# Layer-0 sparse attention: mask and source term combined on the GpSimd engine, arrival waits for gathered rows moved there, softmax link counts renumbered

A Trainium2 kernel in raw Bass, reviewed for correctness before it was run.

## The reference

~~~python
import numpy as np
import jax
import jax.numpy as jnp
def _softmax(x, axis=-1):
    return jax.nn.softmax(x, axis=axis)
def _gelu(x):
    return jax.nn.gelu(x, approximate=True)
def _silu(x):
    return jax.nn.silu(x)
def _sigmoid(x):
    return jax.nn.sigmoid(x)
def _layernorm(x, axis=-1, eps=1e-5):
    m = jnp.mean(x, axis=axis, keepdims=True)
    v = jnp.var(x, axis=axis, keepdims=True)
    return (x - m) / jnp.sqrt(v + eps)
def _scatter_add(tgt, idx, src, axis=0):
    return tgt.at[idx].add(src)
def _segment_sum(src, seg, n):
    return jax.ops.segment_sum(src, seg, n)
kernel_name = 'mk_adj_preln_d2_adj_512_18b143'
def setup_inputs(seed: int = 0):
    np.random.seed(seed)
    _w = jnp.asarray
    def _rec_inputs():
        import jax
        import jax.numpy as jnp
        _gk = jax.random.key(seed)
        x = -0.0005207 + 1.001 * jax.random.normal(jax.random.fold_in(_gk, 1), (4096, 512), jnp.float32)
        _a = jax.random.bernoulli(jax.random.fold_in(_gk, 2), 0.00195312, (4096, 4096))
        adj = _a.astype(jnp.int32)
        return x, adj
    x, adj = _rec_inputs()
    def _L0_gnn_setup():
        import jax, jax.numpy as jnp
        import numpy as np
        ALPHA = 0.2
        NEG_FILL = -9000000000000000.0
        key = jax.random.key(seed)
        k1, k2, k3, k4 = jax.random.split(key, 4)
        N, D, H, F = (4096, 512, 8, 64)
        h = jax.random.normal(k1, (N, D), dtype=jnp.float32)
        adj = jax.random.randint(k2, (N, N), 0, 2, dtype=jnp.int32)
        W = jax.random.normal(k3, (H, D, F), dtype=jnp.float32) * (1.0 / np.sqrt(D))
        a = jax.random.normal(k4, (H, 2 * F), dtype=jnp.float32) * 0.1
        return {'h': h, 'adj': adj, 'W': W, 'a': a}
    _L0_gnn_all = _L0_gnn_setup()
    _L0_gnn_in = {k: v for k, v in _L0_gnn_all.items() if k in ('W', 'a', )}
    del _L0_gnn_all
    def _L1_gnn_setup():
        import jax, jax.numpy as jnp
        import numpy as np
        HEAD_SIZE = 8
        QK_DIM = 512
        V_DIM = 512
        N = 4096
        ATT_DIM = QK_DIM // HEAD_SIZE
        SCALE = ATT_DIM ** (-0.5)
        NEG_FILL = jnp.float32(-9000000000000000.0)
        key = jax.random.key(seed)
        k1, k2, k3, k4 = jax.random.split(key, 4)
        x1 = jax.random.normal(k1, (N, QK_DIM), dtype=jnp.float32)
        x2 = jax.random.normal(k2, (N, QK_DIM), dtype=jnp.float32)
        v = jax.random.normal(k3, (N, V_DIM), dtype=jnp.float32)
        adj = jax.random.randint(k4, (N, N), 0, 2, dtype=jnp.int32)
        return {'x1': x1, 'x2': x2, 'v': v, 'adj': adj}
    _L1_gnn_all = _L1_gnn_setup()
    _L1_gnn_in = {k: v for k, v in _L1_gnn_all.items() if k in ('x2', 'v', )}
    del _L1_gnn_all
    return {
        "x": x,
        "adj": adj,
        "L0_gnn_W": _L0_gnn_in["W"],
        "L0_gnn_a": _L0_gnn_in["a"],
        "L1_gnn_x2": _L1_gnn_in["x2"],
        "L1_gnn_v": _L1_gnn_in["v"],
    }
def reference(x, adj, L0_gnn_W, L0_gnn_a, L1_gnn_x2, L1_gnn_v):
    import jax
    import jax.numpy as jnp
    def _L0_gnn_ref(h, adj, W, a):
        import jax, jax.numpy as jnp
        import numpy as np
        ALPHA = 0.2
        NEG_FILL = -9000000000000000.0
        H, D, F = W.shape
        N = h.shape[0]
        hp = jnp.einsum('nd,hdf->hnf', h, W)
        a_src, a_dst = (a[:, :F], a[:, F:])
        f_src = jnp.einsum('hnf,hf->hn', hp, a_src)
        f_dst = jnp.einsum('hnf,hf->hn', hp, a_dst)
        e = jax.nn.leaky_relu(f_src[:, :, None] + f_dst[:, None, :], ALPHA)
        e = jnp.where(adj[None] > 0, e, NEG_FILL)
        att = jax.nn.softmax(e, axis=-1)
        out = jnp.einsum('hij,hjf->hif', att, hp)
        out = jnp.transpose(out, (1, 0, 2)).reshape(N, H * F)
        return jax.nn.elu(out)
    def _L1_gnn_ref(x1, x2, v, adj):
        import jax, jax.numpy as jnp
        import numpy as np
        HEAD_SIZE = 8
        QK_DIM = 512
        V_DIM = 512
        N = 4096
        ATT_DIM = QK_DIM // HEAD_SIZE
        SCALE = ATT_DIM ** (-0.5)
        NEG_FILL = jnp.float32(-9000000000000000.0)
        n = x1.shape[0]
        q = x1.reshape(n, HEAD_SIZE, -1).transpose(1, 0, 2) * SCALE
        k = x2.reshape(n, HEAD_SIZE, -1).transpose(1, 0, 2)
        vv = v.reshape(n, HEAD_SIZE, -1).transpose(1, 0, 2)
        scores = jnp.einsum('hnd,hmd->hnm', q, k)
        scores = jnp.where(adj > 0, scores, NEG_FILL)
        attn = jax.nn.softmax(scores, axis=-1)
        out = jnp.einsum('hnm,hmd->hnd', attn, vv)
        return out.transpose(1, 0, 2).reshape(n, -1)
    h = jnp.maximum(_layernorm(x, axis=-1), 0.0)
    x = x + _L0_gnn_ref(h, adj, L0_gnn_W, L0_gnn_a)
    h = jnp.maximum(_layernorm(x, axis=-1), 0.0)
    x = x + _L1_gnn_ref(h, L1_gnn_x2, L1_gnn_v, adj)
    return x
_drawn_inputs = setup_inputs
def setup_inputs(seed=0):
    import zlib
    import numpy as np
    out = dict(_drawn_inputs(seed))
    spreads = {}
    factors = {}
    for name, (base, spread) in spreads.items():
        noise = np.random.default_rng([zlib.crc32(name.encode()), seed]).standard_normal(out[name].shape)
        drawn = base * np.exp(spread * noise) if base else spread * noise
        out[name] = jnp.asarray(drawn.astype(out[name].dtype))
    for name, factor in factors.items():
        out[name] = (out[name] * factor).astype(out[name].dtype)
    return out
~~~

## The kernel before

This version passed the check below.

Parts that the change does not touch are left out, as marked.

~~~python
from contextlib import ExitStack
import concourse.bass as bass
from concourse import mybir
FP32 = mybir.dt.float32
BF16 = mybir.dt.bfloat16
I32 = mybir.dt.int32
U32 = mybir.dt.uint32
ALU = mybir.AluOpType
ACT = mybir.ActivationFunctionType
AX = mybir.AxisListType
P = 128
N = 4096
D = 512
H = 8
F = D // H
T = N // P
ROW = D + H
BLK = 512
NB = N // BLK
SCALE = float(F) ** -0.5
ALPHA = 0.2
EPS = 1e-5
BIG = 3.0e38
SEG = 512
NS = N // SEG
TOP = 8
S = 24
SLOT_COUNTS = (4, 2, 2, 2, 2, 4, 4, 4)
CHUNKS = [(sum(SLOT_COUNTS[:c]), m) for c, m in enumerate(SLOT_COUNTS)]
TWIN = 4
AIDED = (3, 2)
LN_EXP_SET = 6
NO_NODE = 2 * N
REC = 36
R_COUNT, R_ROW, R_FSRC = S, S + 1, S + 4
NDEG = S + 1
NEG_FILL = -9.0e15
def hold(engine, tally, sem, value):
    engine.wait_ge(sem, value)
    engine.sem_inc(tally, 1)
# ... lines 41 to 43 left out
def when(engine, sem, value):
    if not isinstance(value, int) or value > 0:
        engine.wait_ge(sem, value)
def hold_when(engine, tally, sem, value):
    if not isinstance(value, int) or value > 0:
        hold(engine, tally, sem, value)
def graph_layers(nc, x, adj, kv, w, a, eye, before, seg_base, degrees, row_index, tile_key, out):
    table = nc.dram_tensor("projected", (N, ROW), FP32).ap()
    records = nc.dram_tensor("records", (N, REC), I32).ap()
# ... lines 53 to 59 left out
    with ctx:
        def sb(name, shape, dt=FP32):
            return ctx.enter_context(nc.sbuf_tensor(name, shape, dt))
        def sem(name):
            return ctx.enter_context(nc.semaphore(name))
        psum = ctx.enter_context(nc.psum_tensor("psum", [P, 8, BLK], FP32))
# ... lines 66 to 77 left out
        with ExitStack() as slots:
            g0 = slots.enter_context(nc.sbuf_tensor("g0", [P, S + TWIN, ROW], FP32))
            gkv = slots.enter_context(nc.sbuf_tensor("gkv", [P, S + TWIN, 2, D], FP32))
# ... lines 81 to 85 left out
def project_and_scan(nc, x_t, adj_t, v_t, table_t, w, a, eye, seg_base_in, bank, ident, eps_c, f_src,
                     found, mean_hp, mean_v, held):
    with ExitStack() as own:
        def sb(name, shape, dt=FP32):
            return own.enter_context(nc.sbuf_tensor(name, shape, dt))
        mine = []
        def sem(name):
            mine.append(nc.alloc_semaphore(name))
            return mine[-1]
        ND = D // P
# ... lines 96 to 145 left out
        NCONST = 4
        LINKS = 2 + 2 * S // TOP - 1
        with nc.Block() as block:
# ... lines 149 to 166 left out
            def _(pool):
# ... lines 168 to 170 left out
                def keep(k, p):
                    pool.wait_ge(compact, LINKS * (k + 1))
                    pool.tensor_copy(found[:, k, 0:S], first[:, p, :]).then_inc(first_kept, 1)
                    hold(pool, held["pool"], hp_copied, k + 1)
# ... lines 175 to 185 left out
            def _(dve):
# ... lines 187 to 193 left out
                for c in range(ND):
                    for s in range(2):
# ... lines 196 to 202 left out
                        dve.tensor_reduce(wa[:, c, D + s * H:D + (s + 1) * H],
                                          wprod[:].rearrange("p (h f) -> p h f", h=H),
                                          AX.X, ALU.add).then_inc(wa_done, 1)
                def statistics(k, p, half):
                    dve.wait_ge(x_in[p], 16 * half + 16)
                    dve.bn_stats(st[:, p, :], xb[:, p, :]).then_inc(stats, 1)
                    yield
# ... lines 210 to 214 left out
                def shortlist(k, p):
                    dve.wait_ge(scanned, k + 1)
                    dve.tensor_tensor(rest[:, p, :], nth[:, p, :], base[:], ALU.add).then_inc(compact, 1)
                    yield
                    dve.wait_ge(compact, LINKS * k + 1)
                    dve.scalar_tensor_tensor(key[:, p, :], nth[:, p, :], float(SEG), rest[:, p, :],
                                             ALU.is_lt, ALU.mult).then_inc(compact, 1)
                    yield
                    hold_when(dve, held["dve"], first_kept, k - 1)
                    for r in range(S // TOP):
# ... lines 225 to 229 left out
                        if r + 1 < S // TOP:
                            hold(dve, held["dve"], compact, LINKS * k + 3 + 2 * r)
                            dve.match_replace(dst[:, p, :], got, src[:, p, :], 0.0).then_inc(compact, 1)
                            yield
                def scan(k, p, half, beside):
                    hold(dve, held["dve"], mask_done, k + 1)
                    for s in range(NS):
# ... lines 237 to 241 left out
                    for steps in beside:
                        for _ in steps:
                            pass
                def tile(k, p, half):
                    beside = [statistics(k, p, half)]
                    if not isinstance(k, int) or k:
# ... lines 248 to 261 left out
            def _(act):
                load_exp_and_ln(nc, act)
                act.wait_ge(sets, 6)
                def masks(k, p, half):
                    act.wait_ge(adj_in[p], 16 * half + 16)
                    when(act, scanned, k - 1)
                    act.activation(mask[:, p, :, 0:SEG], adjb[:, p, :].rearrange("p (s n) -> p s n", s=NS),
                                   ACT.Relu, accum_out=found[:, k, S:S + 1]).then_inc(mask_done, 1)
                def normalise(k, p):
                    act.wait_ge(stats, 3 * k + 3)
                    act.activation(lnv[:, p, :], mv[:, p, 1:2], ACT.Ln, bias=eps_c[:]).then_inc(ln_chain, 1)
                    act.wait_ge(ln_chain, 3 * k + 1)
                    act.activation(rstd[:, p, :], lnv[:, p, :], ACT.Exp, scale=-0.5).then_inc(ln_chain, 1)
# ... lines 275 to 319 left out
            def _(pe):
# ... lines 321 to 323 left out
                pe.matmul(ps_m[:, 0:2 * ND], zero[:], zero[:, 0:2 * ND], start=True, stop=False)
                def tile(k, p, half):
                    pe.wait_ge(h_done, k + 1)
                    when(pe, hT_done, k - 1)
                    for c in range(ND):
                        last = pe.transpose(ps_t[p][:, c * P:(c + 1) * P], hb[:, p, c * P:(c + 1) * P], ident[:])
                    last.then_inc(tr_done, 1)
                    pe.wait_ge(v_in[p], 16 * half + 16)
                    for c in range(ND):
                        pe.matmul(ps_m[:, c:c + 1], hb[:, p, c * P:(c + 1) * P], share[:],
# ... lines 334 to 365 left out
def sort_rows(nc, records, before_in, degrees_in, row_index, tile_key, bank, f_src, found, flagged, n_flagged,
              g0, gkv):
    with ExitStack() as own:
        def sb(name, shape, dt=FP32):
            return own.enter_context(nc.sbuf_tensor(name, shape, dt))
        def sem(name):
            return own.enter_context(nc.semaphore(name))
# ... lines 373 to 393 left out
        HALF = NDEG * T // 2
# ... lines 395 to 401 left out
        with nc.Block() as block:
            @block.sync
            def _(sp):
                sp.dma_start(before_f[:], before_in).then_inc(in_, 16)
                sp.dma_start(deg[:].rearrange("p a t -> p (a t)"),
                             degrees_in.to_broadcast((P, NDEG * T))).then_inc(in_, 16)
                sp.dma_start(keys[:], tile_key.to_broadcast((P, T))).then_inc(in_, 16)
                sp.dma_start(row_of[:], row_index).then_inc(in_, 16)
            @block.vector
            def _(dve):
# ... lines 412 to 449 left out
                for r in range(T // TOP):
                    link(dve.max(fl[:, r * TOP:(r + 1) * TOP], fk[:, r % 2, :]))
                    if r + 1 < T // TOP:
                        link(dve.match_replace(fk[:, (r + 1) % 2, :], fl[:, r * TOP:(r + 1) * TOP],
                                               fk[:, r % 2, :], 0.0))
                dve.tensor_scalar(flagged[:], fl[0:1, :], -1.0, 0.0, ALU.add, ALU.max)
                dve.memset(gkv[:, :, 0, :], 0.0)
            @block.scalar
            def _(act):
                act.wait_ge(sets, 2)
                act.activation(gkv[:, :, 1, :], nil[:, None, 0:D].to_broadcast((P, S + TWIN, D)), ACT.Copy)
                act.activation(g0[:], nil[:, None, 0:ROW].to_broadcast((P, S + TWIN, ROW)), ACT.Copy)
            @block.tensor
            def _(pe):
# ... lines 464 to 471 left out
            def _(pool):
                pool.wait_ge(rank_done, 1)
                for t in range(T):
                    pool.indirect_dma_start(records, bass.IndirectOffsetOnAxis(rank[:, t:t + 1], 0),
                                            rec[:, t, :], None).then_inc(scattered, 16)
                pool.wait_ge(scattered, 16 * T)
def sparse_layers(nc, x, kv, table, records, out, psum, ident, eps_c, found, mean_hp, mean_v, held, g0, gkv):
    with ExitStack() as own:
        def sb(name, shape, dt=FP32):
            return own.enter_context(nc.sbuf_tensor(name, shape, dt))
        def sem(name):
            return own.enter_context(nc.semaphore(name))
        NCH = len(CHUNKS)
        HALF_S = S // 2
        srt = sb("srt", [P, T, REC], I32)
        srt_f = srt[:, :, R_FSRC:REC].bitcast(FP32)
        fill = found[:, :, 0:S]
        some = found[:, :, S:S + 1]
        none = sb("none", [P, T, 1])
# ... lines 491 to 495 left out
        h1 = sb("h1", [P, 1, D])
        y = sb("y", [P, 2, D])
        em = sb("em", [P, D])
        sc = [sb(f"sc{layer}", [P, S, H]) for layer in range(2)]
        pr = [sb(f"pr{layer}", [P, S, H]) for layer in range(2)]
        al = [sb(f"al{layer}", [P, S, H]) for layer in range(2)]
        top = [sb(f"top{layer}", [P, H]) for layer in range(2)]
        den = [sb(f"den{layer}", [P, H]) for layer in range(2)]
        rden = [sb(f"rden{layer}", [P, H]) for layer in range(2)]
        diag = sb("diag", [P, 2, P])
        st = sb("st3", [P, 6])
        mv = sb("mv3", [P, 2])
        negm = sb("negm3", [P, 1])
        lnv = sb("lnv3", [P, 1])
        rstd = sb("rstd3", [P, 1])
        nbias = sb("nbias3", [P, 1])
        acc0 = [psum[:, p, :] for p in range(2)]
        acc1 = [psum[:, 2 + p, :] for p in range(2)]
        PART = 2
        qk = [psum[:, 4 + PART * r:4 + PART * (r + 1), :] for r in range(2)]
        qk_act = sb("qk_act", [P, PART, D])
        srt_in = sem("srt_in")
        cleared = sem("cleared")
        told = sem("told")
        sc_more = sem("sc_more")
        idx_done = sem("idx_done")
        idx1_done = sem("idx1_done")
        idx_out_done = sem("idx_out_done")
        xs_in = sem("xs_in")
        g0_in = [[sem(f"g0_in{c}_{p}") for p in range(2 if s0 < TWIN else 1)] for c, (s0, _) in enumerate(CHUNKS)]
        g0_weighted = [sem(f"g0_weighted{c}") for c in range(NCH)]
        g0_free = [sem(f"g0_free{c}") for c in range(NCH)]
        kv_in = [[sem(f"kv_in{c}_{p}") for p in range(2 if s0 < TWIN else 1)] for c, (s0, _) in enumerate(CHUNKS)]
        aid_ready = sem("aid_ready")
        aid_summed = sem("aid_summed")
        aid_weighted = [sem(f"aid_weighted{layer}") for layer in range(2)]
        qk_done = [sem(f"qk_done{c}") for c in range(NCH)]
        v_weighted = [sem(f"v_weighted{c}") for c in range(NCH)]
        kv_free = [sem(f"kv_free{c}") for c in range(NCH)]
        soft = [sem(f"soft{layer}") for layer in range(2)]
        exp_done = [sem(f"exp_done{layer}") for layer in range(2)]
        LINKS = (9, 6)
        diag_done = sem("diag_done")
        acc0_done = sem("acc0_done")
        acc1_done = sem("acc1_done")
        neg_done = sem("neg_done")
        em_done = sem("em_done")
        fin = sem("fin")
        ln_chain = sem("ln_chain3")
        h1_done = sem("h1_done")
        y_done = sem("y_done")
        out_stored = [sem(f"out_stored{p}") for p in range(2)]
        def slots(engine, k):
            return engine.value_load(srt[0:1, k, R_COUNT:R_COUNT + 1], min_val=0, max_val=S)
        def over_chunks(engine, n, work, start=0, stop=S):
            with ExitStack() as nest:
                for c, (s0, m) in enumerate(CHUNKS):
                    if start <= s0 < stop:
                        if c:
                            nest.enter_context(engine.If(n > s0))
                        work(c, s0, m)
        def place(s, p):
            return s + p * TWIN if s < TWIN else s + TWIN
        def tiles(engine, step):
            for k in range(2):
                step(k, k, 0)
            with engine.Fori(1, T // 2 - 1) as i:
                for p in range(2):
                    step(i * 2 + p, p, i)
            step(T - 2, 0, T // 2 - 1, last=True)
        with nc.Block() as block:
            @block.sync
            def _(sp):
                sp.dma_start(srt[:], records.rearrange("(t p) r -> p t r", p=P)).then_inc(srt_in, 16)
            @block.gpsimd
            def _(pool):
                pool.wait_ge(srt_in, 16)
                def fetch0(k, p):
                    hold_when(pool, held["pool"], h1_done, k - 1)
                    pool.tensor_copy(idx0[:, p, :], srt[:, k, 0:S + 2]).then_inc(idx_done, 1)
                    n = slots(pool, k)
                    hold(pool, held["pool"], idx_done, k + 1)
                    def gather(c, s0, m):
                        hold_when(pool, held["pool"], g0_free[c], k - 1 if s0 < TWIN else k)
                        for s in range(s0, s0 + m):
                            pool.indirect_dma_start(g0[:, place(s, p), :], None, table,
                                                    bass.IndirectOffsetOnAxis(idx0[:, p, s:s + 1], 0),
                                                    bounds_check=N - 1, oob_is_err=False
                                                    ).then_inc(g0_in[c][p if s0 < TWIN else 0], 16)
                    over_chunks(pool, n, gather)
                    hold_when(pool, held["pool"], h1_done, k)
                    pool.indirect_dma_start(xs[:], None, x,
                                            bass.IndirectOffsetOnAxis(idx0[:, p, R_ROW:R_ROW + 1], 0)
                                            ).then_inc(xs_in, 16)
                def fetch1(k, p, n, **part):
                    def gather(c, s0, m):
                        hold_when(pool, held["pool"], kv_free[c], k - 1 if s0 < TWIN else k)
                        for s in range(s0, s0 + m):
                            pool.indirect_dma_start(
                                gkv[:, place(s, p), :, :].rearrange("p k d -> p (k d)"), None, kv,
                                bass.IndirectOffsetOnAxis(idx1[:, p, s:s + 1], 0),
                                bounds_check=N - 1, oob_is_err=False
                                ).then_inc(kv_in[c][p if s0 < TWIN else 0], 16)
                    over_chunks(pool, n, gather, **part)
                def first1(k, p):
                    hold_when(pool, held["pool"], exp_done[1], k - 1)
                    pool.tensor_copy(idx1[:, p, :], srt[:, k, 0:S]).then_inc(idx1_done, 1)
                    hold(pool, held["pool"], idx1_done, k + 1)
                    fetch1(k, p, slots(pool, k), stop=TWIN)
                def rest1(k, p):
                    fetch1(k, p, slots(pool, k), start=TWIN)
                def store(k, p):
                    hold(pool, held["pool"], y_done, k + 1)
                    pool.tensor_copy(idx_out[:, p, :], srt[:, k, R_ROW:R_ROW + 1]).then_inc(idx_out_done, 1)
                    hold(pool, held["pool"], idx_out_done, k + 1)
                    pool.indirect_dma_start(out, bass.IndirectOffsetOnAxis(idx_out[:, p, :], 0),
                                            y[:, p, :], None).then_inc(out_stored[p], 16)
                def step(k, p, half, last=False):
                    first1(k + 1, 1 - p)
                    if not last:
                        fetch0(k + 2, p)
                    if not isinstance(k, int) or k:
                        store(k - 1, 1 - p)
                    rest1(k + 1, 1 - p)
                fetch0(0, 0)
                first1(0, 0)
                rest1(0, 0)
                fetch0(1, 1)
                tiles(pool, step)
                store(T - 2, 0)
                store(T - 1, 1)
                for p in range(2):
                    pool.wait_ge(out_stored[p], 16 * T // 2)
            @block.vector
            def _(dve):
                for layer in range(2):
                    dve.memset(sc[layer][:], 0.0).then_inc(cleared, 1)
                dve.wait_ge(cleared, 2)
                hold(dve, held["dve"], srt_in, 16)
                dve.tensor_scalar(fill, srt[:, :, 0:S], float(N), NEG_FILL, ALU.is_ge, ALU.mult).then_inc(told, 1)
                dve.tensor_scalar(some, srt[:, :, R_COUNT:R_COUNT + 1], 0.0, None, ALU.is_gt).then_inc(told, 1)
                dve.tensor_scalar(none[:], srt[:, :, R_COUNT:R_COUNT + 1], 0.0, None, ALU.is_equal
                                  ).then_inc(told, 1)
                dve.wait_ge(told, 3)
                def of(t, k):
                    return t[:, k:k + 1] if isinstance(k, int) else t[:, bass.ds(k, 1)]
                def by_head(t):
                    return t[:].rearrange("p s h -> p h s")
                def over_slots(t):
                    return t[:, None, :].to_broadcast((P, S, H))
                def query_keys(k, p, half, n):
                    dve.wait_ge(h1_done, k + 1)
                    def work(c, s0, m):
                        if s0 < TWIN:
                            dve.wait_ge(kv_in[c][p], (half + 1) * (16 * m))
                        else:
                            dve.wait_ge(kv_in[c][0], (k + 1) * (16 * m))
                        aided = PART if c == 0 else 0
                        if aided:
                            dve.tensor_tensor(qk_act[:], gkv[:, place(s0, p):place(s0, p) + PART, 0, :],
                                              h1[:].to_broadcast((P, PART, D)), ALU.mult).then_inc(aid_ready, 1)
                        parts = (m - aided) // PART
                        first = s0 + aided
                        for r in range(parts):
                            at = place(first + r * PART, p)
                            dve.tensor_tensor(qk[(first // PART + r) % 2], gkv[:, at:at + PART, 0, :],
                                              h1[:].to_broadcast((P, PART, D)), ALU.mult).then_inc(qk_done[c], 1)
                        for r in range(parts):
                            dve.wait_ge(qk_done[c], k * (2 * parts) + r + 1)
                            dve.tensor_reduce(sc[1][:, first + r * PART:first + (r + 1) * PART, :],
                                              qk[(first // PART + r) % 2].rearrange("p s (h f) -> p s h f", h=H),
                                              AX.X, ALU.add).then_inc(qk_done[c], 1)
                        hold(dve, held["dve"], qk_done[c], (k + 1) * (2 * parts))
                    over_chunks(dve, n, work)
                    dve.wait_ge(aid_summed, k + 1)
                def prepare(k, p, n, half):
                    def work(c, s0, m):
                        if s0 < TWIN:
                            hold(dve, held["dve"], g0_in[c][p], (half + 1) * (16 * m))
                        else:
                            hold(dve, held["dve"], g0_in[c][0], (k + 1) * (16 * m))
                    over_chunks(dve, n, work, stop=HALF_S)
                    for a, b in ((0, TWIN), (TWIN, HALF_S)):
                        dve.tensor_tensor(sc[0][:, a:b, :], g0[:, place(a, p):place(b - 1, p) + 1, D:ROW],
                                          of(srt_f, k).to_broadcast((P, b - a, H)), ALU.add).then_inc(soft[0], 1)
                    with dve.If(n > HALF_S):
                        def work(c, s0, m):
                            hold(dve, held["dve"], g0_in[c][0], (k + 1) * (16 * m))
                        over_chunks(dve, n, work, start=HALF_S)
                        dve.tensor_tensor(sc[0][:, HALF_S:S, :], g0[:, place(HALF_S, p):place(S - 1, p) + 1, D:ROW],
                                          of(srt_f, k).to_broadcast((P, S - HALF_S, H)), ALU.add
                                          ).then_inc(sc_more, 1)
                        hold(dve, held["dve"], sc_more, k + 1)
                    dve.wait_ge(soft[0], k * LINKS[0] + 2)
                    dve.scalar_tensor_tensor(sc[0][:], sc[0][:], ALPHA, sc[0][:], ALU.mult, ALU.max
                                             ).then_inc(soft[0], 1)
                    dve.wait_ge(soft[0], k * LINKS[0] + 3)
                def shift(layer, k, at):
                    dve.tensor_tensor(sc[layer][:], sc[layer][:],
                                      of(fill, k).rearrange("p o s -> p s o").to_broadcast((P, S, H)), ALU.add
                                      ).then_inc(soft[layer], 1)
                    dve.wait_ge(soft[layer], k * LINKS[layer] + at + 1)
                    dve.reduce_max(top[layer][:], by_head(sc[layer]), AX.X).then_inc(soft[layer], 1)
                    dve.wait_ge(soft[layer], k * LINKS[layer] + at + 2)
                    dve.tensor_tensor(sc[layer][:], sc[layer][:], over_slots(top[layer]), ALU.subtract
                                      ).then_inc(soft[layer], 1)
                def attention(layer, k, at):
                    dve.wait_ge(exp_done[layer], k + 1)
                    dve.reduce_sum(den[layer][:], by_head(pr[layer]), AX.X).then_inc(soft[layer], 1)
                    dve.wait_ge(soft[layer], k * LINKS[layer] + at + 1)
                    dve.reciprocal(rden[layer][:], den[layer][:]).then_inc(soft[layer], 1)
                    dve.wait_ge(soft[layer], k * LINKS[layer] + at + 2)
                    dve.scalar_tensor_tensor(al[layer][:], pr[layer][:], some[:, k, :], over_slots(rden[layer]),
                                             ALU.mult, ALU.mult).then_inc(soft[layer], 1)
                    dve.wait_ge(soft[layer], k * LINKS[layer] + at + 3)
                def weigh(layer, k, p, n):
                    def work(c, s0, m):
                        a, b = s0 + (AIDED[layer] if c == 0 else 0), s0 + m
                        at = place(a, p)
                        rows = g0[:, at:at + b - a, 0:D] if layer == 0 else gkv[:, at:at + b - a, 1, :]
                        rows = rows.rearrange("p s (h f) -> p s h f", h=H)
                        dve.tensor_tensor(rows, rows, al[layer][:, a:b, :, None].to_broadcast((P, b - a, H, F)),
                                          ALU.mult).then_inc((g0_weighted, v_weighted)[layer][c], 1)
                    over_chunks(dve, n, work)
                def finish0(k, p, half):
                    dve.wait_ge(em_done, k + 1)
                    when(dve, acc1_done, k - 1)
                    dve.scalar_tensor_tensor(x1[:, p, :], acc0[p], 0.0, em[:], ALU.max, ALU.add).then_inc(fin, 1)
                    dve.wait_ge(xs_in, k * 16 + 16)
                    dve.wait_ge(fin, k * 5 + 1)
                    dve.scalar_tensor_tensor(x1[:, p, :], x1[:, p, :], -1.0, xs[:], ALU.add, ALU.add
                                             ).then_inc(fin, 1)
                    dve.wait_ge(fin, k * 5 + 2)
                    dve.bn_stats(st[:], x1[:, p, :]).then_inc(fin, 1)
                    hold(dve, held["dve"], fin, k * 5 + 3)
                    dve.bn_aggr(mv[:], st[:]).then_inc(fin, 1)
                    dve.wait_ge(fin, k * 5 + 4)
                    dve.tensor_scalar(negm[:], mv[:, 0:1], -1.0, None, ALU.mult).then_inc(fin, 1)
                def layer0(k, p, half):
                    n = slots(dve, k)
                    prepare(k, p, n, half)
                    shift(0, k, 3)
                    attention(0, k, 6)
                    weigh(0, k, p, n)
                def layer1(k, p, half, beside=None):
                    n = slots(dve, k)
                    query_keys(k, p, half, n)
                    shift(1, k, 0)
                    if beside:
                        beside()
                    attention(1, k, 3)
                    weigh(1, k, p, n)
                def step(k, p, half, last=False):
                    layer1(k, p, half, lambda: finish0(k + 1, 1 - p, half + p))
                    if not last:
                        layer0(k + 2, p, half + 1)
                layer0(0, 0, 0)
                finish0(0, 0, 0)
                layer0(1, 1, 0)
                tiles(dve, step)
                layer1(T - 1, 1, T // 2 - 1)
            @block.scalar
            def _(act):
                act.wait_ge(told, 3)
                def exponentials(layer, k):
                    act.wait_ge(soft[layer], k * LINKS[layer] + (6, 3)[layer])
                    act.activation(pr[layer][:], sc[layer][:], ACT.Exp, scale=(1.0, SCALE)[layer]
                                   ).then_inc(exp_done[layer], 1)
                def add_up_products(k):
                    act.wait_ge(aid_ready, k + 1)
                    for s in range(PART):
                        for h in range(H):
                            part = qk_act[:, s, h * F:(h + 1) * F]
                            last = act.activation(part, part, ACT.Copy, accum_out=sc[1][:, s, h:h + 1])
                    last.then_inc(aid_summed, 1)
                def weigh(layer, k, p):
                    act.wait_ge(soft[layer], k * LINKS[layer] + LINKS[layer])
                    for s in range(AIDED[layer]):
                        for h in range(H):
                            at = place(s, p)
                            row = g0[:, at, :] if layer == 0 else gkv[:, at, 1, :]
                            row = row[:, h * F:(h + 1) * F]
                            last = act.activation(row, row, ACT.Copy, scale=al[layer][:, s, h:h + 1])
# ... lines 779 to 784 left out
                def normalise(k, p):
                    act.wait_ge(fin, k * 5 + 5)
                    act.activation(lnv[:], mv[:, 1:2], ACT.Ln, bias=eps_c[:]).then_inc(ln_chain, 1)
                    act.wait_ge(ln_chain, k * 3 + 1)
                    act.activation(rstd[:], lnv[:], ACT.Exp, scale=-0.5).then_inc(ln_chain, 1)
                    act.wait_ge(ln_chain, k * 3 + 2)
                    act.activation(nbias[:], negm[:], ACT.Copy, scale=rstd[:]).then_inc(ln_chain, 1)
                    act.wait_ge(ln_chain, k * 3 + 3)
                    act.activation(h1[:, 0, :], x1[:, p, :], ACT.Relu, bias=nbias[:], scale=rstd[:]
                                   ).then_inc(h1_done, 1)
                def diagonal(k, p):
                    act.activation(diag[:, p, :], ident[:], ACT.Copy, scale=none[:, k, :]).then_inc(diag_done, 1)
                def output(k, p, half):
                    act.wait_ge(acc1_done, k + 1)
                    when(act, out_stored[p], 16 * half)
                    act.activation(y[:, p, :], acc1[p], ACT.Copy).then_inc(y_done, 1)
                def step(k, p, half, last=False):
                    add_up_products(k)
                    negative_part(k + 1, 1 - p)
                    exponentials(1, k)
                    normalise(k + 1, 1 - p)
                    weigh(1, k, p)
                    if not last:
                        exponentials(0, k + 2)
                        weigh(0, k + 2, p)
                    output(k, p, half)
                    if not last:
                        diagonal(k + 2, p)
# ... lines 813 to 826 left out
            def _(pe):
                pe.wait_ge(srt_in, 16)
                def add_up(layer, k, n, acc, weighted, free, rows):
                    def add(c, s0, m):
                        pe.wait_ge(weighted[c], k + 1)
                        first = AIDED[layer] if c == 0 else s0
# ... lines 833 to 847 left out
                def layer1(k, p, n):
# ... lines 849 to 851 left out
                    pe.matmul(acc1[p], ident[:], x1[:, p, :], start=False, stop=True).then_inc(acc1_done, 1)
                def step(k, p, half, last=False):
                    layer1(k, p, slots(pe, k))
                    if not last:
# ... lines 856 to 860 left out
def dense_layers(nc, x_t, adj_t, table_t, kv_t, out_t, bank, ident, eps_c, f_src, held, flagged, n_flagged):
    ctx = ExitStack()
    with ctx:
        def sb(name, shape, dt=FP32):
            return ctx.enter_context(nc.sbuf_tensor(name, shape, dt))
        def sem(name):
            return ctx.enter_context(nc.semaphore(name))
# ... lines 868 to 912 left out
        with nc.Block() as block:
# ... lines 914 to 932 left out
            def _(dve):
# ... lines 934 to 936 left out
                def attend(s, u, h):
                    dve.scalar_tensor_tensor(e[:], fill[:], NEG_FILL, e[:], ALU.add, ALU.min
                                             ).then_inc(s["masked"], 1)
                    dve.wait_ge(s["masked"], u + 1)
                    dve.reduce_max(nm[:], e[:], AX.X).then_inc(s["top"], 1)
                    dve.wait_ge(s["top"], u + 1)
                    dve.tensor_scalar(nm[:], nm[:], -1.0 if s is s0 else -SCALE, None, ALU.mult
                                      ).then_inc(s["shift"], 1)
                    dve.wait_ge(s["exp"], u + 1)
                    dve.reciprocal(rden[:], den[:]).then_inc(s["rden"], 1)
# ... lines 947 to 951 left out
                with dve.If(n > 0):
                    dve.wait_ge(table_in, 16)
                    with dve.Fori(0, n) as g:
                        t = dve.value_load(flagged[0:1, bass.ds(g, 1)], min_val=0, max_val=T - 1)
                        dve.wait_ge(xa_in, g * 32 + 32)
                        dve.tensor_scalar(fill[:], adj_b, 0.0, BIG, ALU.is_gt, ALU.mult).then_inc(fill_done, 1)
                        with dve.Fori(0, H) as h:
                            u = g * H + h
                            dve.wait_ge(s0["weighted"], u + 1)
                            dve.tensor_copy(val[:], hp[:, :, bass.ds(h * F, F)]).then_inc(s0["head"], 1)
                            dve.tensor_copy(fdc[:], hp[:, :, bass.ds(h + D, 1)].rearrange("p t o -> p (t o)")
                                            ).then_inc(s0["head"], 1)
# ... lines 964 to 975 left out
                        dve.wait_ge(out_stored, g * 16 + 1)
                        dve.scalar_tensor_tensor(t0[:], o[:], 0.0, t0e[:], ALU.max, ALU.add).then_inc(acc0, 1)
                        dve.wait_ge(acc0, g + 1)
                        dve.scalar_tensor_tensor(x0[:], t0[:], -1.0, x0[:], ALU.add, ALU.add).then_inc(x1_done, 1)
                        dve.wait_ge(x1_done, g + 1)
                        dve.bn_stats(st[:], x0[:]).then_inc(stats, 1)
# ... lines 982 to 987 left out
                        with dve.Fori(0, H) as h:
                            u = g * H + h
                            dve.wait_ge(s1["weighted"], u + 1)
                            dve.tensor_copy(q[:], h1[:, bass.ds(h * F, F)]).then_inc(s1["head"], 1)
                            for b in range(NB):
                                dve.wait_ge(s1["block"], u * NB + b + 1)
# ... lines 994 to 996 left out
                        dve.wait_ge(s1["out"], (g + 1) * H + 1)
                        dve.tensor_tensor(t0[:], o[:], x0[:], ALU.add).then_inc(tile_done, 1)
            @block.scalar
            def _(act):
                def attend(s, u):
                    act.wait_ge(s["shift"], u + 1)
                    act.activation(e[:], e[:], ACT.Exp, bias=nm[:], scale=1.0 if s is s0 else SCALE,
                                   accum_out=den[:]).then_inc(s["exp"], 1)
# ... lines 1005 to 1012 left out
                with act.If(n > 0):
                    with act.Fori(0, n) as g:
# ... lines 1015 to 1020 left out
                        act.wait_ge(stats, 2 * g + 2)
                        act.activation(lnv[:], mv[:, 1:2], ACT.Ln, bias=eps_c[:]).then_inc(lnd, 1)
                        act.wait_ge(lnd, g + 1)
                        act.activation(rstd[:], lnv[:], ACT.Exp, scale=-0.5).then_inc(rstd_done, 1)
                        act.wait_ge(nb_done, g + 1)
                        act.activation(h1[:], x0[:], ACT.Relu, bias=nb[:], scale=rstd[:]).then_inc(h1_done, 1)
                        with act.Fori(0, H) as h:
                            u = g * H + h
# ... lines 1029 to 1036 left out
            def _(pe):
                PB = BLK // P
# ... lines 1039 to 1092 left out
def kernel(x, adj, L0_gnn_W, L0_gnn_a, L1_gnn_x2, L1_gnn_v):
# ... lines 1094 to 1096 left out
    arrays = {
# ... lines 1098 to 1104 left out
        "seg_base": np.tile(np.repeat(np.arange(NS, dtype=np.float32) * SEG + 1, TOP), (P, 1)),
# ... lines 1106 to 1110 left out
    args = {n: nc.dram_tensor(f"in_{n}", v.shape, mybir.dt.from_np(v.dtype), kind="ExternalInput").ap()
            for n, v in arrays.items()}
    out = nc.dram_tensor("out", (N, D), FP32, kind="ExternalOutput").ap()
# ... lines 1114 to 1117 left out
~~~

## The change

The change takes work off the Vector engine in the sparse layers. GpSimd computes `bias` = mask fill + source score per tile while it is issuing gathers, so layer 0 adds one tensor to the gathered destination scores and drops the separate fill pass. GpSimd also waits for the gathers chunk by chunk and publishes a single `g0_ready`, sparing the Vector engine its nested branches. Layer 1 keeps its own fill add, which moves into `query_keys`, and the `soft` counts are renumbered to match.

~~~diff
--- before.py
+++ after.py
@@ -501,8 +501,9 @@
         al = [sb(f"al{layer}", [P, S, H]) for layer in range(2)]
         top = [sb(f"top{layer}", [P, H]) for layer in range(2)]
         den = [sb(f"den{layer}", [P, H]) for layer in range(2)]
         rden = [sb(f"rden{layer}", [P, H]) for layer in range(2)]
+        bias = sb("bias", [P, S, H])
         diag = sb("diag", [P, 2, P])
         st = sb("st3", [P, 6])
         mv = sb("mv3", [P, 2])
         negm = sb("negm3", [P, 1])
@@ -522,8 +523,10 @@
         idx1_done = sem("idx1_done")
         idx_out_done = sem("idx_out_done")
         xs_in = sem("xs_in")
         g0_in = [[sem(f"g0_in{c}_{p}") for p in range(2 if s0 < TWIN else 1)] for c, (s0, _) in enumerate(CHUNKS)]
+        g0_ready = sem("g0_ready")
+        bias_done = sem("bias_done")
         g0_weighted = [sem(f"g0_weighted{c}") for c in range(NCH)]
         g0_free = [sem(f"g0_free{c}") for c in range(NCH)]
         kv_in = [[sem(f"kv_in{c}_{p}") for p in range(2 if s0 < TWIN else 1)] for c, (s0, _) in enumerate(CHUNKS)]
         aid_ready = sem("aid_ready")
@@ -533,9 +536,9 @@
         v_weighted = [sem(f"v_weighted{c}") for c in range(NCH)]
         kv_free = [sem(f"kv_free{c}") for c in range(NCH)]
         soft = [sem(f"soft{layer}") for layer in range(2)]
         exp_done = [sem(f"exp_done{layer}") for layer in range(2)]
-        LINKS = (9, 6)
+        LINKS = (8, 6)
         diag_done = sem("diag_done")
         acc0_done = sem("acc0_done")
         acc1_done = sem("acc1_done")
         neg_done = sem("neg_done")
@@ -555,8 +558,10 @@
                             nest.enter_context(engine.If(n > s0))
                         work(c, s0, m)
         def place(s, p):
             return s + p * TWIN if s < TWIN else s + TWIN
+        def of(t, k):
+            return t[:, k:k + 1] if isinstance(k, int) else t[:, bass.ds(k, 1)]
         def tiles(engine, step):
             for k in range(2):
                 step(k, k, 0)
             with engine.Fori(1, T // 2 - 1) as i:
@@ -569,8 +574,9 @@
                 sp.dma_start(srt[:], records.rearrange("(t p) r -> p t r", p=P)).then_inc(srt_in, 16)
             @block.gpsimd
             def _(pool):
                 pool.wait_ge(srt_in, 16)
+                pool.wait_ge(told, 3)
                 def fetch0(k, p):
                     hold_when(pool, held["pool"], h1_done, k - 1)
                     pool.tensor_copy(idx0[:, p, :], srt[:, k, 0:S + 2]).then_inc(idx_done, 1)
                     n = slots(pool, k)
@@ -582,12 +588,23 @@
                                                     bass.IndirectOffsetOnAxis(idx0[:, p, s:s + 1], 0),
                                                     bounds_check=N - 1, oob_is_err=False
                                                     ).then_inc(g0_in[c][p if s0 < TWIN else 0], 16)
                     over_chunks(pool, n, gather)
+                    hold_when(pool, held["pool"], exp_done[0], k)
+                    pool.tensor_tensor(bias[:], of(fill, k).rearrange("p o s -> p s o").to_broadcast((P, S, H)),
+                                       of(srt_f, k).to_broadcast((P, S, H)), ALU.add).then_inc(bias_done, 1)
                     hold_when(pool, held["pool"], h1_done, k)
                     pool.indirect_dma_start(xs[:], None, x,
                                             bass.IndirectOffsetOnAxis(idx0[:, p, R_ROW:R_ROW + 1], 0)
                                             ).then_inc(xs_in, 16)
+                def await0(k, p, half):
+                    def arrived(c, s0, m):
+                        if s0 < TWIN:
+                            hold(pool, held["pool"], g0_in[c][p], (half + 1) * (16 * m))
+                        else:
+                            hold(pool, held["pool"], g0_in[c][0], (k + 1) * (16 * m))
+                    over_chunks(pool, slots(pool, k), arrived)
+                    pool.sem_inc(g0_ready, 1)
                 def fetch1(k, p, n, **part):
                     def gather(c, s0, m):
                         hold_when(pool, held["pool"], kv_free[c], k - 1 if s0 < TWIN else k)
                         for s in range(s0, s0 + m):
@@ -615,13 +632,17 @@
                     if not last:
                         fetch0(k + 2, p)
                     if not isinstance(k, int) or k:
                         store(k - 1, 1 - p)
+                    if not last:
+                        await0(k + 2, p, half + 1)
                     rest1(k + 1, 1 - p)
                 fetch0(0, 0)
                 first1(0, 0)
+                await0(0, 0, 0)
                 rest1(0, 0)
                 fetch0(1, 1)
+                await0(1, 1, 0)
                 tiles(pool, step)
                 store(T - 2, 0)
                 store(T - 1, 1)
                 for p in range(2):
@@ -636,10 +657,8 @@
                 dve.tensor_scalar(some, srt[:, :, R_COUNT:R_COUNT + 1], 0.0, None, ALU.is_gt).then_inc(told, 1)
                 dve.tensor_scalar(none[:], srt[:, :, R_COUNT:R_COUNT + 1], 0.0, None, ALU.is_equal
                                   ).then_inc(told, 1)
                 dve.wait_ge(told, 3)
-                def of(t, k):
-                    return t[:, k:k + 1] if isinstance(k, int) else t[:, bass.ds(k, 1)]
                 def by_head(t):
                     return t[:].rearrange("p s h -> p h s")
                 def over_slots(t):
                     return t[:, None, :].to_broadcast((P, S, H))
@@ -667,37 +686,30 @@
                                               AX.X, ALU.add).then_inc(qk_done[c], 1)
                         hold(dve, held["dve"], qk_done[c], (k + 1) * (2 * parts))
                     over_chunks(dve, n, work)
                     dve.wait_ge(aid_summed, k + 1)
-                def prepare(k, p, n, half):
-                    def work(c, s0, m):
-                        if s0 < TWIN:
-                            hold(dve, held["dve"], g0_in[c][p], (half + 1) * (16 * m))
-                        else:
-                            hold(dve, held["dve"], g0_in[c][0], (k + 1) * (16 * m))
-                    over_chunks(dve, n, work, stop=HALF_S)
+                    dve.tensor_tensor(sc[1][:], sc[1][:],
+                                      of(fill, k).rearrange("p o s -> p s o").to_broadcast((P, S, H)), ALU.add
+                                      ).then_inc(soft[1], 1)
+                    dve.wait_ge(soft[1], k * LINKS[1] + 1)
+                def prepare(k, p, n):
+                    dve.wait_ge(bias_done, k + 1)
+                    dve.wait_ge(g0_ready, k + 1)
                     for a, b in ((0, TWIN), (TWIN, HALF_S)):
                         dve.tensor_tensor(sc[0][:, a:b, :], g0[:, place(a, p):place(b - 1, p) + 1, D:ROW],
-                                          of(srt_f, k).to_broadcast((P, b - a, H)), ALU.add).then_inc(soft[0], 1)
+                                          bias[:, a:b, :], ALU.add).then_inc(soft[0], 1)
                     with dve.If(n > HALF_S):
-                        def work(c, s0, m):
-                            hold(dve, held["dve"], g0_in[c][0], (k + 1) * (16 * m))
-                        over_chunks(dve, n, work, start=HALF_S)
                         dve.tensor_tensor(sc[0][:, HALF_S:S, :], g0[:, place(HALF_S, p):place(S - 1, p) + 1, D:ROW],
-                                          of(srt_f, k).to_broadcast((P, S - HALF_S, H)), ALU.add
+                                          bias[:, HALF_S:S, :], ALU.add
                                           ).then_inc(sc_more, 1)
                         hold(dve, held["dve"], sc_more, k + 1)
                     dve.wait_ge(soft[0], k * LINKS[0] + 2)
                     dve.scalar_tensor_tensor(sc[0][:], sc[0][:], ALPHA, sc[0][:], ALU.mult, ALU.max
                                              ).then_inc(soft[0], 1)
                     dve.wait_ge(soft[0], k * LINKS[0] + 3)
                 def shift(layer, k, at):
-                    dve.tensor_tensor(sc[layer][:], sc[layer][:],
-                                      of(fill, k).rearrange("p o s -> p s o").to_broadcast((P, S, H)), ALU.add
-                                      ).then_inc(soft[layer], 1)
+                    dve.reduce_max(top[layer][:], by_head(sc[layer]), AX.X).then_inc(soft[layer], 1)
                     dve.wait_ge(soft[layer], k * LINKS[layer] + at + 1)
-                    dve.reduce_max(top[layer][:], by_head(sc[layer]), AX.X).then_inc(soft[layer], 1)
-                    dve.wait_ge(soft[layer], k * LINKS[layer] + at + 2)
                     dve.tensor_tensor(sc[layer][:], sc[layer][:], over_slots(top[layer]), ALU.subtract
                                       ).then_inc(soft[layer], 1)
                 def attention(layer, k, at):
                     dve.wait_ge(exp_done[layer], k + 1)
@@ -732,16 +744,16 @@
                     dve.wait_ge(fin, k * 5 + 4)
                     dve.tensor_scalar(negm[:], mv[:, 0:1], -1.0, None, ALU.mult).then_inc(fin, 1)
                 def layer0(k, p, half):
                     n = slots(dve, k)
-                    prepare(k, p, n, half)
+                    prepare(k, p, n)
                     shift(0, k, 3)
-                    attention(0, k, 6)
+                    attention(0, k, 5)
                     weigh(0, k, p, n)
                 def layer1(k, p, half, beside=None):
                     n = slots(dve, k)
                     query_keys(k, p, half, n)
-                    shift(1, k, 0)
+                    shift(1, k, 1)
                     if beside:
                         beside()
                     attention(1, k, 3)
                     weigh(1, k, p, n)
@@ -757,9 +769,9 @@
             @block.scalar
             def _(act):
                 act.wait_ge(told, 3)
                 def exponentials(layer, k):
-                    act.wait_ge(soft[layer], k * LINKS[layer] + (6, 3)[layer])
+                    act.wait_ge(soft[layer], k * LINKS[layer] + (5, 3)[layer])
                     act.activation(pr[layer][:], sc[layer][:], ACT.Exp, scale=(1.0, SCALE)[layer]
                                    ).then_inc(exp_done[layer], 1)
                 def add_up_products(k):
                     act.wait_ge(aid_ready, k + 1)
~~~

## The check

The check is the build for the chip, then a run in the instruction-level simulator with its race detector on. The run must end, and the outputs must be finite and agree with the reference within bounds. The ways it can end:

A. it passes
B. a data race: two accesses to the same memory (SBUF, PSUM or DRAM) that nothing orders, a PSUM bank conflict among them
C. a semaphore race: a wait that different increments can meet, or an increment or clear that is not ordered with a wait and can change what the wait sees
D. deadlock or hang: instructions wait on each other for ever, whether the build finds the cycle, the simulator stops, or the run times out
E. NaN or inf turns up in an output or on the way
F. wrong values: finite, but they differ from the reference by more than the check allows
G. a read of memory that was never written or still holds another tile's data, or an access out of bounds
H. the build refuses the kernel: no space, an operand or instruction that the hardware rules do not allow, or a check of the builder such as low-precision accumulation
I. the chip stops the program with an error

## The review, before the run

**Mask coverage of `sc[0]` (least trusted).** The old `shift` added `fill` to all 24 slots of `sc[layer]` for every tile. That hid whatever sat in slots the tile had not written. The new layer 0 receives the mask only through `bias`, in two places:
- Slots 0–11 are always rewritten, by `for a, b in ((0, TWIN), (TWIN, HALF_S))`.
- Slots 12–23 are rewritten only inside `with dve.If(n > HALF_S)`.

When `n <= 12`, slots 12–23 keep the previous tile's contents. The full-width `scalar_tensor_tensor(sc[0][:], sc[0][:], ALPHA, ...)`, `reduce_max`, subtract, exp and `reduce_sum(den...)` still include them.

This case does occur. Waits such as `(k + 1) * (16 * m)` and `sc_more, k + 1` only work if `n` never increases with `k`, so tiles run in descending degree. Degrees are Binomial(4096, 1/512), with mean 8. About 6% of rows, roughly 260, exceed 12. Tiles 0 and 1, and possibly tile 2, take the branch; the other 29 or 30 tiles skip it.

Two effects follow:
- A real score in slot 12 of the last wide tile survives into the next tile as a finite, unmasked value. It enters `den` immediately for those partitions.
- A masked slot holds 0.2 × −9e15 = −1.8e15 after the leaky ReLU. Each later tile multiplies it by 0.2 and subtracts `top`. After 20 tiles it is about −19, and after 21 about −4. From about tile 23 on, all twelve stale slots settle near 0.2x − top, about −1.

In those last tiles a row has six real neighbours or fewer, while twelve phantom terms of about 0.3 each join `den`. Layer-0 attention then shrinks to under half for over a thousand rows. `weigh` and the matmuls skip the unfetched chunks, so only the denominator is wrong. Everything stays finite: exponents are at most 0 and `den` is positive. Layer-0 errors near 0.2 pass straight through the residual into the output.

**Mask before leaky ReLU.** For slots that are rewritten this is safe. −9e15 absorbs the scores, and −1.8e15 still exponentiates to 0. Rows with no neighbours give equal scores and are zeroed by `some`.

**`soft` counts.** Layer 0: two adds, leaky ReLU (3), max (4), subtract (5), then 6, 7, 8. This matches `LINKS[0] = 8`, `exponentials` at 5 and `attention(0, k, 5)`. Layer 1: fill (1), max (2), subtract (3), then 4–6. This matches `shift(1, k, 1)` and `LINKS[1] = 6`.

**`bias` buffer.** GpSimd writes it and `bias_done >= k + 1` orders the Vector reads. The overwrite for tile k waits on `exp_done[0] >= k`. That implies `soft[0]` reached (k−1)·8+5, after every read by tile k−1, including the `sc_more` branch. Safe.

**Inputs of `bias`.** `pool.wait_ge(told, 3)` covers `fill`, and `srt_in` covers `srt_f`. Both broadcast to (P, 24, 8) and all operands are in SBUF, which GpSimd may access.

**`g0_ready`.** One increment per tile follows all `g0_in` waits. `await0(k + 2, p, half + 1)` uses the thresholds the old `prepare` used. The two prologue calls plus steps 0 to T−3 give T increments. Safe.

**Deadlock.** `await0` waits only on already issued DMAs. `fetch0(k + 2)` needs `exponentials(0, k + 1)`, which runs in ScalarE step k−1 and depends on `await0(k + 1)` in GpSimd step k−1. In the prologue, `await0(0,0,0)` precedes `fetch0(1, 1)`. No cycle.

**Layer 1.** `query_keys` adds `fill` to all of `sc[1]` after `aid_summed`, so stale chunks there stay masked.

**Uninitialised reads.** `sc` is memset, and `g0` and `gkv` are filled beforehand. None found.

**Space.** `bias` adds 768 bytes per partition beside about 173 KB for `g0` and `gkv`. My estimate is tight but under 208 KiB.

Chances: A 4%, B 2%, C 1%, D 2%, E 1%, F 84%, G 1%, H 4%, I 1%.

Forecast: F

## The result

The version gave wrong values.

~~~text
output 0 (4096, 512): relative error 1.075e-01 (under 2e-2 is asked for); farthest at (2415, 506): -1.7697710990905762 for 0.5868678689002991
~~~

## The repair

A later version passed the same check. Against the failing version:

~~~diff
--- before.py
+++ after.py
@@ -476,19 +476,18 @@
                                             rec[:, t, :], None).then_inc(scattered, 16)
                 pool.wait_ge(scattered, 16 * T)
 def sparse_layers(nc, x, kv, table, records, out, psum, ident, eps_c, found, mean_hp, mean_v, held, g0, gkv):
     with ExitStack() as own:
         def sb(name, shape, dt=FP32):
             return own.enter_context(nc.sbuf_tensor(name, shape, dt))
         def sem(name):
             return own.enter_context(nc.semaphore(name))
         NCH = len(CHUNKS)
-        HALF_S = S // 2
         srt = sb("srt", [P, T, REC], I32)
         srt_f = srt[:, :, R_FSRC:REC].bitcast(FP32)
         fill = found[:, :, 0:S]
         some = found[:, :, S:S + 1]
         none = sb("none", [P, T, 1])
         idx0 = sb("idx0", [P, 2, S + 2], I32)
         idx1 = sb("idx1", [P, 2, S], I32)
         idx_out = sb("idx_out", [P, 2, 1], I32)
         xs = sb("xs", [P, D])
@@ -512,19 +511,18 @@
         nbias = sb("nbias3", [P, 1])
         acc0 = [psum[:, p, :] for p in range(2)]
         acc1 = [psum[:, 2 + p, :] for p in range(2)]
         PART = 2
         qk = [psum[:, 4 + PART * r:4 + PART * (r + 1), :] for r in range(2)]
         qk_act = sb("qk_act", [P, PART, D])
         srt_in = sem("srt_in")
         cleared = sem("cleared")
         told = sem("told")
-        sc_more = sem("sc_more")
         idx_done = sem("idx_done")
         idx1_done = sem("idx1_done")
         idx_out_done = sem("idx_out_done")
         xs_in = sem("xs_in")
         g0_in = [[sem(f"g0_in{c}_{p}") for p in range(2 if s0 < TWIN else 1)] for c, (s0, _) in enumerate(CHUNKS)]
         g0_ready = sem("g0_ready")
         bias_done = sem("bias_done")
         g0_weighted = [sem(f"g0_weighted{c}") for c in range(NCH)]
         g0_free = [sem(f"g0_free{c}") for c in range(NCH)]
@@ -685,29 +683,24 @@
                                               qk[(first // PART + r) % 2].rearrange("p s (h f) -> p s h f", h=H),
                                               AX.X, ALU.add).then_inc(qk_done[c], 1)
                         hold(dve, held["dve"], qk_done[c], (k + 1) * (2 * parts))
                     over_chunks(dve, n, work)
                     dve.wait_ge(aid_summed, k + 1)
                     dve.tensor_tensor(sc[1][:], sc[1][:],
                                       of(fill, k).rearrange("p o s -> p s o").to_broadcast((P, S, H)), ALU.add
                                       ).then_inc(soft[1], 1)
                     dve.wait_ge(soft[1], k * LINKS[1] + 1)
-                def prepare(k, p, n):
+                def prepare(k, p):
                     dve.wait_ge(bias_done, k + 1)
                     dve.wait_ge(g0_ready, k + 1)
-                    for a, b in ((0, TWIN), (TWIN, HALF_S)):
+                    for a, b in ((0, TWIN), (TWIN, S)):
                         dve.tensor_tensor(sc[0][:, a:b, :], g0[:, place(a, p):place(b - 1, p) + 1, D:ROW],
                                           bias[:, a:b, :], ALU.add).then_inc(soft[0], 1)
-                    with dve.If(n > HALF_S):
-                        dve.tensor_tensor(sc[0][:, HALF_S:S, :], g0[:, place(HALF_S, p):place(S - 1, p) + 1, D:ROW],
-                                          bias[:, HALF_S:S, :], ALU.add
-                                          ).then_inc(sc_more, 1)
-                        hold(dve, held["dve"], sc_more, k + 1)
                     dve.wait_ge(soft[0], k * LINKS[0] + 2)
                     dve.scalar_tensor_tensor(sc[0][:], sc[0][:], ALPHA, sc[0][:], ALU.mult, ALU.max
                                              ).then_inc(soft[0], 1)
                     dve.wait_ge(soft[0], k * LINKS[0] + 3)
                 def shift(layer, k, at):
                     dve.reduce_max(top[layer][:], by_head(sc[layer]), AX.X).then_inc(soft[layer], 1)
                     dve.wait_ge(soft[layer], k * LINKS[layer] + at + 1)
                     dve.tensor_tensor(sc[layer][:], sc[layer][:], over_slots(top[layer]), ALU.subtract
                                       ).then_inc(soft[layer], 1)
@@ -739,19 +732,19 @@
                                              ).then_inc(fin, 1)
                     dve.wait_ge(fin, k * 5 + 2)
                     dve.bn_stats(st[:], x1[:, p, :]).then_inc(fin, 1)
                     hold(dve, held["dve"], fin, k * 5 + 3)
                     dve.bn_aggr(mv[:], st[:]).then_inc(fin, 1)
                     dve.wait_ge(fin, k * 5 + 4)
                     dve.tensor_scalar(negm[:], mv[:, 0:1], -1.0, None, ALU.mult).then_inc(fin, 1)
                 def layer0(k, p, half):
                     n = slots(dve, k)
-                    prepare(k, p, n)
+                    prepare(k, p)
                     shift(0, k, 3)
                     attention(0, k, 5)
                     weigh(0, k, p, n)
                 def layer1(k, p, half, beside=None):
                     n = slots(dve, k)
                     query_keys(k, p, half, n)
                     shift(1, k, 1)
                     if beside:
                         beside()
~~~

## Which parts matter

Each of these was run through the same check:

- the repair without its part at lines 485 to 485 (from `HALF_S = S // 2`) of the failing version: passed the check
- the repair without its part at lines 521 to 521 (from `sc_more = sem("sc_more")`) of the failing version: passed the check

## Why

**Fault.** The change moved layer 0's mask and left twelve slots uncovered. In the version before, `shift` added `of(fill, k)` to all 24 slots of `sc[0]` in every tile. Whatever a slot without a neighbour held, it left that add at about −9e15 or below, and in any row with a neighbour its exponential was 0. The failing version removes that add and carries the mask in `bias`, which reaches `sc[0]` only where `prepare` rewrites it:

- slots 0 to 11, through `for a, b in ((0, TWIN), (TWIN, HALF_S)):`, in every tile;
- slots 12 to 23, only inside `with dve.If(n > HALF_S):`.

`sc[0]` is one buffer for all tiles, updated in place. When `n <= 12`, slots 12 to 23 keep the last tile's result, yet `scalar_tensor_tensor(sc[0][:], ...)`, `reduce_max`, the subtraction, the exponential and `reduce_sum` run over all 24.

**Arithmetic.** A stale value v becomes leaky(v) − top in each such tile.

- A real score left by the last tile that took the branch is finite and counts in `den` at once.
- A masked slot leaves that tile at 0.2 × −9e15 = −1.8e15. Each later tile multiplies it by 0.2 and subtracts top, so j tiles on it is about −1.8e15 × 0.2^j: about −19 at j = 20 and −4 at j = 21. Soon after that it is small enough to count.

The mean degree is 8 (4096 × 0.00195), and tiles run in falling degree, as the `(k + 1)` thresholds require. Only the first two or three of 32 tiles should exceed 12, so the last tiles carry twelve phantom terms in `den`. When `n <= 12`, `weigh` skips the chunks from slot 12 on, so no row is added for them. Layer 0's weights then sum to less than 1. All values stay finite, which fits a relative error of 1.075e-01 and no other complaint.

**Repair.** The second range becomes `(TWIN, S)` and the `If` goes. Every slot of `sc[0]` is now rewritten in each tile from `g0` plus `bias`.

Unfetched slots read columns `D:ROW` of `g0`. These hold the initial fill or an older tile's scores, because the weighting touches only the `F`-wide heads in `0:D`. For such slots `bias` holds `NEG_FILL`, so in any row with a neighbour they end at exponential 0; a row with none is zeroed by `some`.

The adds still make two increments of `soft[0]`, so `LINKS` stays `(8, 6)`. With `n` never rising, no later gather writes the chunks that are read unfetched. This cures the fault rather than hiding it.

**Parts with no effect.** Deleting `HALF_S = S // 2` and deleting `sc_more = sem("sc_more")` are clean-up: the repair passed without the one and, in a separate run, without the other. Dropping `n` from `prepare` only follows from the `If` going (not run alone).

**Not settled.** 2415 in (2415, 506) is an output row, and `store` scatters by row, so the message does not name the tile. Which tile last took the branch, and how much of the worst element comes through layer 1's queries, is not shown.

## On a chip

Yes: a chip would give the same kind of wrong output with no error, since the instructions named in the code do not rewrite slots 12 to 23 of `sc[0]` from new scores when `n <= 12`, and then reduce over them. This rests on the code alone. The simulator's checks raised nothing, and only the comparison with the reference caught it.

## The review in hindsight

The review was right in letter and mechanism. The deciding step was to ask what the old full-width `fill` add had covered, then compare it with what `prepare` rewrites: "When `n <= 12`, slots 12–23 keep the previous tile's contents." It then showed that the case occurs, from the degree distribution and the falling order. It also followed the masked value through repeated factors of 0.2 until it was no longer negligible. Without that step, −1.8e15 looks like a mask that lasts.

Clearing the rest was sound too: the repair leaves the `soft` numbering, `bias`, `g0_ready`, `await0` and the layer 1 fill add unchanged, and it passed.

One estimate should not be read as a bound. "Layer-0 errors near 0.2 pass straight through the residual" is a typical size, and the worst element was off by about 2.36. A row with one or two neighbours and a large projected value can lose far more than 0.2 when its denominator gains several phantom terms. The changed queries of layer 1 were not considered either.

## What to carry to other kernels

When a full-width masking or clearing pass is folded into the writes that precede it, list which elements those writes cover on every path, conditionals included, and compare that with the range of each later reduction. A conditional write into a buffer kept across iterations may be safe only because a later unconditional pass overrides the stale part. Follow a large negative fill through every in-place step of later iterations: a factor of 0.2 per tile wears −1.8e15 down to ordinary scores in a little over twenty tiles.
